# A change to a kernel

A Trainium2 kernel in raw Bass. Each change is traced through the code before it is run; then its result is given, and at the end why.

## The inputs

From the reference program:

~~~python
kernel_name = 'mk_flamingo_gated_d4_seqx_r8_5f686c'
~~~

The reference program's inputs, by name, type and shape:

~~~text
x: float32 [8, 128, 512]
ctx_4096: float32 [8, 128, 512]
mask_BxSxS2_bk0: bool [8, 128, 128]
g_xattn: float32 [4]
g_ffn: float32 [4]
L0_xattn_position_bias: float32 [32, 128, 128]
L0_xattn_ln_weight: float32 [512]
L0_xattn_w_q: float32 [4096, 512]
L0_xattn_w_k: float32 [4096, 512]
L0_xattn_w_v: float32 [4096, 512]
L0_xattn_w_out: float32 [512, 4096]
L0_ffn_W_base: float32 [512, 512]
L0_ffn_b_base: float32 [512]
L0_ffn_W_router: float32 [8, 512]
L0_ffn_A_stack: float32 [8, 16, 512]
L0_ffn_B_stack: float32 [8, 512, 16]
L1_xattn_Wq: float32 [1536, 512]
L1_xattn_Wk: float32 [384, 512]
L1_xattn_Wv: float32 [384, 512]
L1_xattn_Wo: float32 [512, 1536]
L1_ffn_W_base: float32 [512, 512]
L1_ffn_b_base: float32 [512]
L1_ffn_W_gate: float32 [8, 512]
L1_ffn_A: float32 [8, 16, 512]
L1_ffn_B: float32 [8, 512, 16]
L2_xattn_Wq: float32 [512, 512]
L2_xattn_bq: float32 [512]
L2_xattn_Wk: float32 [512, 512]
L2_xattn_bk: float32 [512]
L2_ffn_weight_q: int32 [512, 512]
L2_ffn_scale: float32 [512, 8]
L2_ffn_zp: float32 [512, 8]
L2_ffn_bias: float32 [512]
L3_xattn_Wq: float32 [512, 512]
L3_xattn_bq: float32 [512]
L3_xattn_Wk: float32 [512, 128]
L3_xattn_bk: float32 [128]
L3_xattn_Wv: float32 [512, 128]
L3_xattn_bv: float32 [128]
L3_xattn_Wo: float32 [512, 512]
L3_xattn_bo: float32 [512]
L3_ffn_w_gate: float32 [256, 512]
L3_ffn_s_wgate: float32 [256]
L3_ffn_w_up: float32 [256, 512]
L3_ffn_s_wup: float32 [256]
L3_ffn_w_down: float32 [512, 256]
L3_ffn_s_wdown: float32 [512]
L3_ffn_inv_gate: float32 [512]
L3_ffn_inv_up: float32 [512]
L3_ffn_inv_inter: float32 [256]
~~~

## The kernel

This version passes the check below. Parts that the changes do not touch are left out, as marked.

~~~python
from contextlib import ExitStack
import concourse.bass as bass
from concourse import mybir
F32 = mybir.dt.float32
F32R = mybir.dt.float32r
BF16 = mybir.dt.bfloat16
U8 = mybir.dt.uint8
U32 = mybir.dt.uint32
I32 = mybir.dt.int32
ALU = mybir.AluOpType
ACT = mybir.ActivationFunctionType
AX_X = mybir.AxisListType.X
P = 128
NB = 8
D = 512
# ... lines 16 to 42 left out
def build(nc, A, out):
    with ExitStack() as ctx:
# ... lines 45 to 54 left out
        x_res = sb(ctx, "x_res", [P, NB, D])
# ... lines 56 to 60 left out
        stat = sb(ctx, "stat", [P, NB, 6])
# ... lines 62 to 256 left out
        def _(sp):
# ... lines 258 to 268 left out
            for k in range(NPAIR):
                sp.dma_start(x_res[:, 2 * k:2 * k + 2, :], x_dram[:, 2 * k:2 * k + 2, :]).then_inc(S(f"x{k}_loaded"), 16)
# ... lines 271 to 355 left out
            with sp.Fori(0, NB) as b:
                sp.wait_ge(S("res"), NB * L3F + b + 1)
                sp.dma_start(out_dram[:, b, :], x_res[:, b, :]).then_inc(S("stored"), 16)
            sp.wait_ge(S("stored"), 16 * NB)
        @block.gpsimd
        def _(pool):
# ... lines 362 to 384 left out
                split("k", p + 2)
            with pool.Fori(0, NHP - 2) as p:
                weights(p)
            split("v", NHP - 1)
            split("o", NHP - 2)
            split("o", NHP - 1)
            def rsqrt(n):
                pool.wait_ge(S("var_ready"), n + 1)
                pool.tensor_tensor(rstd[:, 0:2], ve[:, 0:2], neg_half[:, 0:2], ALU.pow).then_inc(S("rstd_ready"), 1)
            def add_bias(L, i, t):
                for j in range(2):
                    pool.wait_ge(S("res"), NB * L + 2 * i + j - 1)
                    pool.tensor_tensor(xb[:, j, :], x_res[:, 2 * i + j, :], t[:], ALU.add).then_inc(S("xb_ready"), 1)
            rsqrt(0)
            pool.wait_ge(S("tb_ready"), 1)
            def ffn_pool(L, t):
                def body(i, last):
                    add_bias(L, i, t)
                    if L != L2F:
                        rsqrt(NPAIR * (L - 1) + i + 1)
                    elif not last:
                        rsqrt(NPAIR * (L - 1) + i + 2)
                return body
            def rest(parts, raw, name, n=1, c0=0, c1=DC):
                pool.wait_ge(S(name + "_hi"), n)
                for c in range(c0, c1):
                    e = pool.tensor_tensor(parts[1][:, c, :], raw[:, c, :], parts[0][:, c, :].bitcast(F32), ALU.subtract)
                if c1 == DC:
                    e.then_inc(S(name + "_lo"), 1)
            def context_rest(n):
                rest(cTpp, cTp, "cT", n + 1)
                pool.drain().then_inc(S("cT_used"), 1)
            def x1_end():
                pool.wait_ge(S("ffn_out"), NB)
                context_rest(0)
                rest(wq1, wq1_raw, "wq1", 1, 3, DC)
            pairs_split(pool, ffn_pool(L0F, tb["f0"]), nothing, lambda: rest(wq1, wq1_raw, "wq1", 1, 0, 3), x1_end)
            def x1_pool(i, last):
                rsqrt(NPAIR * (L1X - 1) + i + 1)
                if not last:
                    context_rest(i + 1)
            pairs_ahead(pool, x1_pool)
            def x2_end():
                context_rest(NPAIR)
                rest(wk2, raw2["k"], "wk2", 1, 2, DC)
            def x2_weights():
                rest(wq2, raw2["q"], "wq2")
                rest(wk2, raw2["k"], "wk2", 1, 0, 2)
            pairs_split(pool, ffn_pool(L1F, tb["f1"]), nothing, x2_weights, x2_end)
            context_rest(NPAIR + 1)
            def x2_pool(i, last):
                rsqrt(NPAIR * (L2X - 1) + i + 1)
                if not (isinstance(i, int) and i + 2 >= NPAIR):
                    context_rest(NPAIR + i + 2)
            pairs_split(pool, x2_pool, nothing, nothing, nothing)
            rest(w2, zp2, "w2")
            pool.wait_ge(S("res"), NB * (L2X + 1))
            pool.memset(kmask[:], 1.0)
            pool.memset(vbd[:], 0.0)
            pool.drain()
            pool.affine_select(out=kmask[:], in_=kmask[:], compare_op=ALU.is_ge, fill=0.0, base=0,
                               pattern=[[-HD3, 2], [-2 * HD3, KV3 // 2]], channel_multiplier=1)
            pool.drain()
            pool.affine_select(out=kmask[:], in_=kmask[:], compare_op=ALU.is_ge, fill=0.0, base=HD3 - 1,
                               pattern=[[HD3, 2], [2 * HD3, KV3 // 2]], channel_multiplier=-1).then_inc(S("kmask_ready"), 1)
            rsqrt(NPAIR * (L2F - 1) + 1)
            pairs_ahead(pool, ffn_pool(L2F, tb["f2"]))
            def f3_rsqrt(n):
                pool.wait_ge(S("f3_var"), n + 1)
                pool.tensor_tensor(rstd[:, 2:4], ve[:, 2:4], neg_half[:, 2:4], ALU.pow).then_inc(S("f3_rstd"), 1)
            def f3_smooth(n, j, w):
                pool.wait_ge(S("f3_xh"), 2 * n + j + 1)
                pool.tensor_tensor(xs[:, j, w, :], xh[:, j, :], inv3[:, w, :], ALU.mult).then_inc(S("f3_xs"), 1)
            pool.wait_ge(S("f3_ld"), 9 * 16)
            pool.wait_ge(S("tb_ready"), 2)
            def x3_pool(i, first, last):
                for u in range(U3):
                    pool.wait_ge(S("x3_rs"), U3 * i + u + 1)
                    pool.tensor_tensor(p3[:, u % 3, 0:4], p3[:, u % 3, 0:4],
                                       rs[:, u % 3, 0:4].unsqueeze(2).to_broadcast([P, 4, P]),
# ... lines 465 to 471 stand in the diff
                    if u >= G3 and not first:
                        f3_smooth(i - 1, (u - G3) // 2, u % 2)
            x3_pool(0, True, False)
            with pool.Fori(1, NPAIR - 1) as i:
                x3_pool(i, False, False)
            x3_pool(NPAIR - 1, False, True)
            f3_rsqrt(NPAIR - 1)
            for j in range(2):
                for w in range(2):
                    f3_smooth(NPAIR - 1, j, w)
            def f3_add(i):
                for j in range(2):
                    pool.wait_ge(S("f3_yd"), 2 * i + j + 2)
                    pool.tensor_tensor(x_res[:, 2 * i + j, :], x_res[:, 2 * i + j, :], yd[:, j, :], ALU.add).then_inc(S("res"), 1)
            pairs(pool, f3_add)
        @block.scalar
        def _(act):
            for c in range(DC):
                act.wait_ge(S(f"c{c}_loaded"), 16)
                act.activation(cT[0][:, c, :], c_raw[:, c, :], ACT.Copy).then_inc(S("c_hi"), 1)
            def round_w(m, n, used, count):
                act.wait_ge(S(f"w{m}_ld"), 16 * (n + 1))
                if used:
                    act.wait_ge(S(used), count)
                act.activation(w_part[m][0][:], w_stage[m][:], ACT.Copy).then_inc(S(f"w{m}_hi"), 1)
            def store_unit(p, par, u, order):
                act.wait_ge(S("pj"), UNITS * p + order + 1)
                src = bank(order % 2)
                if u < 8:
                    t = qT if u < 4 else kT
                    h, half = (u % 4) // 2, u % 2
                    act.activation(t[:, par, h, half * 512:(half + 1) * 512], src, ACT.Copy).then_inc(S("pj_out"), 1)
                else:
                    v = u - 8
                    act.activation(vA[:, par, 2 * v:2 * v + 2, :], src.rearrange("p (b n) -> p b n", b=2),
                                   ACT.Copy).then_inc(S("pj_out"), 1)
            round_w("k", 0, None, 0)
            act.wait_ge(S("c_lo"), DC)
            for u in range(4, 8):
                store_unit(0, 0, u, u - 4)
            round_w("v", 0, None, 0)
            round_w("q", 0, None, 0)
            for u in range(8, 12):
                for b in (2 * (u - 8), 2 * (u - 8) + 1):
                    act.wait_ge(S("xw_ready"), b + 1)
                    act.activation(xT[0][:, :, b * P:(b + 1) * P], xw[b % 4], ACT.Copy).then_inc(S("x_hi"), 1)
                store_unit(0, 0, u, u - 4)
            act.wait_ge(S("g_loaded"), 48)
            act.activation(gates[:], gates[:], ACT.Tanh).then_inc(S("gates_ready"), 1)
            round_w("k", 1, "pj", 4)
            act.wait_ge(S("xr_used"), NB)
            for u in range(4):
                store_unit(0, 0, u, u + 8)
            round_w("q", 1, "pj", 12)
            def exps(p, g):
                act.wait_ge(S("m_ready"), 4 * p + g + 1)
                for t in range(4):
                    e = act.activation(sA[:, g % 2, t, :], sA[:, g % 2, t, :], ACT.Exp, bias=nmA[:, g % 2, t:t + 1],
                                       scale=-1.0, accum_out=smA[:, g % 2, t:t + 1])
                e.then_inc(S("e_done"), 1)
            def store_pT(p, g):
                act.wait_ge(S("tp"), 4 * p + g + 1)
                act.activation(pTA[:, g % 2, :], bank(4), ACT.Copy).then_inc(S("pT_ready"), 1)
            def store_at(p, g):
                act.wait_ge(S("pv"), 4 * p + g + 1)
                act.activation(atT[0][:, g // 2, (g % 2) * 512:(g % 2 + 1) * 512], bank(5), ACT.Copy)\
                   .then_inc(S("at_hi"), 1)
            def head_pair(p, par, proj, last_q):
                def unit(u):
                    if proj:
                        store_unit(p + 1, 1 - par, u, u)
                unit(0)
                exps(p, 0)
                unit(1)
                if proj:
                    round_w("v", p + 1, "pj", UNITS * p + 12)
                    round_w("o", p, "o_done", NB * p + 1)
                store_pT(p, 0)
                unit(2)
                exps(p, 1)
# ... lines 552 to 760 left out
        def _(pe):
# ... lines 762 to 805 left out
            def head_pair(p, par, hold=False, last=False):
# ... lines 807 to 829 left out
                def out_products(p, b0, b1):
                    for b in range(b0, b1):
# ... lines 832 to 1034 left out
            def x2_product(w, t, b0, done):
                for oc in range(DC):
                    mm = split_product(bank(b0 + oc // 2)[:, (oc % 2) * PT2:(oc % 2 + 1) * PT2],
                                       lambda l, c: w[l][:, c, oc * P:(oc + 1) * P], lambda r, c: t[r][:, c, :])
                    if oc % 2 == 1:
                        mm.then_inc(S(done), 1)
# ... lines 1041 to 1092 left out
            def x3_pe(i, first, last):
# ... lines 1094 to 1128 left out
                if not first:
# ... lines 1130 to 1163 left out
                        mm = pe.transpose(bank(j)[:, c * P:(c + 1) * P], iq[:, j, c * P:(c + 1) * P], ident[:])
                    mm.then_inc(S("f3_itr"), 1)
                pe.wait_ge(S("f3_yd"), 2 * i + 1)
                for j in range(2):
                    pe.wait_ge(S("f3_iT"), 2 * i + j + 1)
                    for c in range(IC3):
                        mm = pe.matmul(bank(6 + j), iT[:, j, c, :], wd3[:, c, :], start=c == 0, stop=c == IC3 - 1)
                    mm.then_inc(S("f3_out"), 1)
            turn_xn(L0F, 0)
            ffn_pe(L0F, "f0")
            pe.wait_ge(S("wkv1_lo"), 2)
            pairs_ahead(pe, x1_pe)
            ffn_pe(L1F, "f1")
            pe.wait_ge(S("wq2_lo"), 1)
            x2_queries(0)
            pe.wait_ge(S("wk2_lo"), 1)
            pe.wait_ge(S("res"), NB * L2X)
            x2_keys(0)
            pairs_ahead(pe, x2_pe)
            pe.wait_ge(S("w2_lo"), 1)
            pairs_ahead(pe, f2_pe)
            pe.wait_ge(S("x3_ld"), 7 * 16)
            pe.wait_ge(S("res"), NB * L3X)
            x3_keys_values(0)
            x3_pe(0, True, False)
            with pe.Fori(1, NPAIR - 1) as i:
                x3_pe(i, False, False)
            x3_pe(NPAIR - 1, False, True)
            pe.wait_ge(S("f3_ld"), 9 * 16)
            pe.sem_inc(S("f3_yd"), 1)
            f3_turn(0)
            f3_gate_up(0)
            pe.wait_ge(S("res"), NB * L3F)
            with pe.Fori(0, NPAIR - 1) as i:
                f3_turn(i + 1)
                f3_gate_up(i + 1)
                f3_down(i)
            f3_down(NPAIR - 1)
        @block.vector
        def _(dve):
            dve.sem_inc(S("at_lo"), 1)
            dve.sem_inc(S("o_added"), 2)
            for c in range(DC):
                dve.wait_ge(S("c_hi"), c + 1)
                dve.tensor_tensor(cT[1][:, c, :], c_raw[:, c, :], cT[0][:, c, :].bitcast(F32),
                                  ALU.subtract).then_inc(S("c_lo"), 1)
            for b in range(NB):
                if b % 2 == 0:
                    dve.wait_ge(S(f"x{b // 2}_loaded"), 16)
                dve.bn_stats(stat[:, b, :], x_res[:, b, :])
            dve.drain()
            for b in range(NB):
                dve.bn_aggr(mv[:, b, :], stat[:, b, :])
            dve.drain()
            dve.tensor_scalar(ve[:], mv[:, :, 1], EPS, None, ALU.add)
            dve.drain()
            dve.reciprocal(rv[:], ve[:])
            dve.drain()
            dve.tensor_tensor(ms[:], mv[:, :, 1], rv[:], ALU.mult)
            dve.drain()
            dve.tensor_scalar(ms[:], ms[:], EPS, None, ALU.add).then_inc(S("a_var"), 1)
            dve.wait_ge(S("a_rstd"), 1)
            for b in range(NB):
                dve.tensor_scalar(x_res[:, b, :], x_res[:, b, :], mv[:, b, 0:1], rstd[:, b:b + 1], ALU.subtract, ALU.mult)
                dve.drain()
                dve.tensor_scalar(xr[:, b, :], x_res[:, b, :], rr[:, b:b + 1], None, ALU.mult).then_inc(S("xr_ready"), 1)
            dve.wait_ge(S("g_loaded"), 48)
            def x_lo(b):
                dve.wait_ge(S("x_hi"), b + 1)
                dve.tensor_tensor(xT[1][:, :, b * P:(b + 1) * P], xw[b % 4], xT[0][:, :, b * P:(b + 1) * P].bitcast(F32),
                                  ALU.subtract).then_inc(S("x_split"), 1)
            for b in range(NB):
                dve.wait_ge(S("xr_used"), b + 1)
                if b >= 4:
                    dve.wait_ge(S("x_split"), b - 3)
                dve.tensor_tensor(xw[b % 4], bank(4 + b % 2).rearrange("p (c t) -> p c t", c=DC),
                                  ln_w[:].unsqueeze(2).to_broadcast([P, DC, P]), ALU.mult).then_inc(S("xw_ready"), 1)
                if b >= 1:
                    x_lo(b - 1)
            x_lo(NB - 1)
# ... lines 1244 to 1251 stand in the diff
                    dve.bn_aggr(mv[:, k + j, :], stat[:, k + j, :])
                dve.drain()
                dve.tensor_scalar(ve[:, k:k + 2], mv[:, k:k + 2, 1], EPS, None, ALU.add).then_inc(S(done), 1)
            def ln_apply(n, b0):
                dve.wait_ge(S("rstd_ready"), n + 1)
                if not (isinstance(n, int) and n == 0):
                    dve.wait_ge(S("tr"), 2 * n)
                for j in range(2):
                    dve.tensor_scalar(xn[:, j, :], x_res[:, b0 + j, :], mv[:, j, 0:1], rstd[:, j:j + 1],
                                      ALU.subtract, ALU.mult).then_inc(S("xn_ready"), 1)
            def head_pair(p, par, it, hold=False, last=False):
                def scores(g):
                    s, h, hb = sA[:, g % 2], g // 2, g % 2
                    if g == 0:
                        dve.wait_ge(S(f"pb{par}_ld"), 16 * (it + 1))
                    dve.wait_ge(S("s_done"), 4 * p + g + 1)
                    dve.tensor_tensor(s, bank(2 + g % 2).rearrange("p (t k) -> p t k", t=4),
                                      pbias[:, par, h, :].unsqueeze(1).to_broadcast([P, 4, P]), ALU.add)\
                       .then_inc(S("s_added"), 1)
                    dve.drain()
                    for t in range(4):
                        e = dve.tensor_tensor_reduce(out=s[:, t, :], in0=s[:, t, :], in1=madd[:, 4 * hb + t, :], scale=-1.0,
                                                     scalar=0.1 * BIG, op0=ALU.add, op1=ALU.min,
                                                     accum_out=nmA[:, g % 2, t:t + 1])
                    e.then_inc(S("m_ready"), 1)
                def norm(g):
                    dve.wait_ge(S("e_done"), 4 * p + g + 1)
                    dve.tensor_scalar(rsA[:, g % 2], smA[:, g % 2], SUM_FLOOR, None, ALU.max)
                    dve.drain()
                    dve.reciprocal(rsA[:, g % 2], rsA[:, g % 2])
                    dve.drain()
                    for t in range(4):
                        e = dve.tensor_scalar(sA[:, g % 2, t, :], sA[:, g % 2, t, :], rsA[:, g % 2, t:t + 1], None, ALU.mult)
                    e.then_inc(S("p_ready"), 1)
                def rest(g):
                    dve.wait_ge(S("at_hi"), 4 * p + g + 1)
                    at = slice((g % 2) * 512, (g % 2 + 1) * 512)
                    dve.tensor_tensor(atT[1][:, g // 2, at], bank(5), atT[0][:, g // 2, at].bitcast(F32), ALU.subtract)\
                       .then_inc(S("at_lo"), 1)
                def add_out(p, b):
                    dve.wait_ge(S("o_done"), NB * p + b + 2)
                    dve.tensor_tensor(x_res[:, b, :], bank(6 + b % 2), x_res[:, b, :], ALU.add).then_inc(S("o_added"), 1)
                if last:
                    scores(0)
                    scores(1)
                    add_out(p - 1, 0)
                    norm(0)
                    add_out(p - 1, 1)
                    add_out(p - 1, 2)
                    norm(1)
                    add_out(p - 1, 3)
                    scores(2)
                    rest(0)
                    add_out(p - 1, 4)
                    add_out(p - 1, 5)
                    norm(2)
                    add_out(p - 1, 6)
                    add_out(p - 1, 7)
                    scores(3)
                    rest(1)
                    norm(3)
                    rest(2)
                else:
                    scores(0)
                    norm(0)
                    for g in range(1, 4):
                        scores(g)
                        norm(g)
                        rest(g - 1)
                if last:
                    def begin_sum(b):
                        dve.scalar_tensor_tensor(out=x_res[:, b, :], in0=x_res[:, b, :], scalar=gates[:, 0:1],
                                                 in1=x_raw[:, b, :], op0=ALU.mult, op1=ALU.add)
                    dve.wait_ge(S("x_again"), 32)
                    for b in range(NB // 2):
                        begin_sum(b)
                    rest(3)
                    for b in range(NB // 2, NB):
                        begin_sum(b)
                    dve.drain()
                    for b in range(NB):
                        dve.wait_ge(S("o_done"), NB * p + b + 2)
                        dve.scalar_tensor_tensor(out=x_res[:, b, :], in0=bank(6 + b % 2), scalar=gates[:, 0:1],
                                                 in1=x_res[:, b, :], op0=ALU.mult, op1=ALU.add).then_inc(S("res"), 1)
                        if b == 3:
                            ln_stats(0)
# ... lines 1338 to 1354 left out
            def next_stats(i):
                ln_stats(2 * i + 2 if not isinstance(i, int) else (2 * i + 2) % NB)
# ... lines 1357 to 1367 left out
            def update(i, j, src, gate, add):
                dve.scalar_tensor_tensor(out=x_res[:, 2 * i + j, :], in0=src, scalar=gates[:, gate:gate + 1], in1=add,
# ... lines 1370 to 1418 left out
            def x1_dve(i, last):
# ... lines 1420 to 1470 left out
                for kv in range(KV1):
                    row_max(kv, 0)
                    row_max(kv, 1)
                    norm(kv, 0)
                    norm(kv, 1)
                    probs_lo(kv, 0)
                    if kv + 1 < KV1:
                        queries_lo(kv + 1, 0, 2)
                    probs_lo(kv, 1)
                    attended(kv)
                    if kv + 1 < KV1:
                        queries_lo(kv + 1, 2, NCH)
                dve.wait_ge(S("x1_pv"), 8 * i + 8)
                next_apply(L1X, i)
                for j in range(2):
                    dve.wait_ge(S("x1_out"), 2 * i + j + 1)
                    update(i, j, bank(6 + j), 1, x_res[:, 2 * i + j, :])
                    if j == 0:
                        next_lo(L1X, i, last)
            def x2_keys(i):
                for c in range(DC):
                    if c % 2 == 0:
                        dve.wait_ge(S("k2_mm"), 2 * i + c // 2 + 1)
                    dve.tensor_scalar(k2[:, c, :], bank(4 + c // 2)[:, (c % 2) * PT2:(c % 2 + 1) * PT2], bk2[:, c:c + 1], None,
                                      ALU.add).then_inc(S("k2_ready"), 1)
            def x2_dve(i, last):
                next_stats(i)
                next_apply(L2X, i)
                for j in range(2):
                    dve.wait_ge(S("x2_s"), 2 * i + j + 1)
                    dve.tensor_reduce(nm[:, j, 0:1], bank(6 + j)[:, 0:P], AX_X, ALU.max, negate=True).then_inc(S("x2_max"), 1)
                for j in range(2):
                    dve.wait_ge(S("x2_e"), 2 * i + j + 1)
                    recip_scale(j, 1)
                    dve.tensor_scalar(p2[:, j, :], p2[:, j, :], rs[:, j, 0:1], None, ALU.mult).then_inc(S("x2_p"), 1)
                next_lo(L2X, i, last)
                if not last:
                    x2_keys(i + 1)
                for j in range(2):
                    dve.wait_ge(S("x2_out"), 2 * i + j + 1)
                    update(i, j, bank(6 + j), 2, x_res[:, 2 * i + j, :])
            def f2_dve(i, last):
                next_apply(L2F, i)
                for j in range(2):
                    dve.wait_ge(S("f2_out"), 2 * i + j + 1)
                    dve.wait_ge(S("xb_ready"), 2 * NB + 2 * i + j + 1)
                    update(i, j, bank(4 + j), 6, xb[:, j, :])
                    if not last:
                        part_lo(L2F, i + 1, j)
                        if j == 0:
                            next_stats(i + 1)
            def scales(dst, inv, amax):
                dve.drain()
                dve.tensor_scalar(dst, amax, 1.0 / QMAX, 1e-8, ALU.mult, ALU.max)
                dve.drain()
                dve.reciprocal(inv, dst)
                dve.drain()
            def f3_apply(i):
                dve.wait_ge(S("f3_rstd"), i + 1)
                for j in range(2):
                    dve.tensor_scalar(xh[:, j, :], x_res[:, 2 * i + j, :], mv[:, 2 + j, 0:1], rstd[:, 2 + j:3 + j],
                                      ALU.subtract, ALU.mult).then_inc(S("f3_xh"), 1)
            def f3_max(i, j, w):
                dve.wait_ge(S("f3_xs"), 4 * i + 2 * j + w + 1)
                dve.tensor_reduce(am[:, j, w:w + 1], xs[:, j, w, :], AX_X, ALU.max, apply_absolute_value=True)
            def f3_scales(i):
                scales(xsc[:, i], rsc[:], am[:])
            def f3_round(i):
                for j in range(2):
                    for w in range(2):
                        dve.tensor_scalar(qs[:, i, j, w, :], xs[:, j, w, :], rsc[:, j, w:w + 1], ROUND, ALU.mult, ALU.add)
            def x3_dve(i, first, last):
                dve.wait_ge(S("kv3_mm"), 2 * i + 1)
                for j in range(2):
                    dve.scalar_tensor_tensor(out=kbd[:, j], in0=bank(4)[:, j * P:(j + 1) * P].unsqueeze(1).to_broadcast([P, KV3, P]),
                                             scalar=bk3[:, 0:1], in1=kmask[:].rearrange("p o h -> p (o h)").unsqueeze(2)
                                             .to_broadcast([P, KV3, P]),
                                             op0=ALU.add, op1=ALU.mult).then_inc(S("kv3_ready"), 1)
                dve.wait_ge(S("kv3_mm"), 2 * i + 2)
                for j in range(2):
# ... lines 1551 to 1556 stand in the diff
                                      AX_X, ALU.max, negate=True).then_inc(S("x3_max"), 1)
                def sums(u, h):
                    dve.wait_ge(S("x3_e"), 2 * (U3 * i + u) + h + 1)
                    k = slice(4 * h, 4 * h + 4)
                    r = dve.reciprocal(rs[:, u % 3, k], sm[:, u % 3, k])
                    if h == 0:
                        r.then_inc(S("x3_rs"), 1)
                    else:
                        dve.drain()
                        dve.tensor_tensor(p3[:, u % 3, k], p3[:, u % 3, k], rs[:, u % 3, k].unsqueeze(2).to_broadcast([P, 4, P]),
                                          ALU.mult).then_inc(S("x3_p1"), 1)
                def attended(j):
                    dve.wait_ge(S("x3_pv"), U3 * i + G3 * (j + 1))
                    dve.tensor_copy(y3[:, j], bank(6 + j).rearrange("p (g t) -> p g t", g=G3)).then_inc(S("y3_ready"), 1)
                def updated(i, j):
                    dve.wait_ge(S("x3_out"), 2 * i + j + 1)
                    dve.wait_ge(S("xb_ready"), 3 * NB + 2 * i + j + 1)
                    update(i, j, bank(6 + j), 3, xb[:, j, :])
                def between(u):
                    if u == 0 and not first:
# ... lines 1577 to 1586 stand in the diff
                    if u > G3 and not first:
                        f3_max(i - 1, (u - G3 - 1) // 2, (u - G3 - 1) % 2)
                row_max(0, 0)
                row_max(0, 1)
                row_max(1, 0)
                sums(0, 0)
                row_max(1, 1)
                sums(0, 1)
                sums(1, 0)
                for u in range(U3):
                    if u == G3:
                        attended(0)
                    if u + 2 < U3:
                        row_max(u + 2, 0)
                    if u + 1 < U3:
                        sums(u + 1, 1)
                    if u + 2 < U3:
                        row_max(u + 2, 1)
                        sums(u + 2, 0)
                    between(u)
                    if u == G3 + 2:
                        updated(i, 0)
                attended(1)
                if last:
                    f3_clip(0)
                if not first:
                    f3_max(i - 1, 1, 1)
                    f3_scales(i - 1)
                    f3_round(i - 1)
                if last:
                    updated(i, 1)
            def f3_clip(i):
                if not (isinstance(i, int) and i == 0):
                    dve.wait_ge(S("f3_tr"), 4 * i)
                for j in range(2):
                    for w in range(2):
                        dve.tensor_scalar(qc[:, j, w, :], qs[:, i, j, w, :], ROUND + QMAX, ROUND - QMAX, ALU.min, ALU.max)\
                           .then_inc(S("f3_q"), 1)
            def f3_gates(i):
                for j in range(2):
                    dve.wait_ge(S("f3_gu"), 2 * i + j + 1)
                    for w in range(2):
                        e = dve.scalar_tensor_tensor(out=gu[:, j, w, :], in0=bank(4 + j)[:, w * I3:(w + 1) * I3],
                                                     scalar=xsc[:, i, j, w:w + 1], in1=sgu3[:, w, :], op0=ALU.mult, op1=ALU.mult)
                    e.then_inc(S("f3_g"), 1)
            def f3_swiglu(i):
                dve.wait_ge(S("f3_e"), 2 * i + 2)
                dve.tensor_scalar(sg[:], eg[:], 1.0, None, ALU.add)
                dve.drain()
                dve.reciprocal(sg[:], sg[:])
                for w in range(2):
                    dve.drain()
                    dve.tensor_tensor(sg[:], sg[:], gu[:, :, w, :], ALU.mult)
                dve.drain()
                dve.tensor_scalar(ih[:], sg[:], SWIGLU_LIMIT, -SWIGLU_LIMIT, ALU.min, ALU.max)
                dve.drain()
                dve.tensor_tensor(it_[:], ih[:], invi[:].unsqueeze(1).to_broadcast([P, 2, I3]), ALU.mult)
                dve.drain()
                dve.tensor_reduce(ami[:], it_[:], AX_X, ALU.max, apply_absolute_value=True)
            def f3_quantise(i):
                scales(isc[:, i], iri[:], ami[:])
                for j in range(2):
                    dve.tensor_scalar(iq[:, j, :], it_[:, j, :], iri[:, j:j + 1], ROUND, ALU.mult, ALU.add)
                dve.drain()
                for j in range(2):
                    dve.tensor_scalar(iq[:, j, :], iq[:, j, :], ROUND + QMAX, ROUND - QMAX, ALU.min, ALU.max)\
                       .then_inc(S("f3_iq"), 1)
            def f3_products(i):
                for j in range(2):
                    if not (isinstance(i, int) and i == 0):
                        dve.wait_ge(S("res"), NB * L3F + 2 * i + j - 1)
                    dve.wait_ge(S("f3_out"), 2 * i + j + 1)
                    dve.scalar_tensor_tensor(out=yd[:, j, :], in0=bank(6 + j), scalar=isc[:, i, j:j + 1], in1=sd3[:],
                                             op0=ALU.mult, op1=ALU.mult).then_inc(S("f3_yd"), 1)
            ffn_dve(L0F, 4, 2.0)
            pairs_ahead(dve, x1_dve)
            ffn_dve(L1F, 5, 1.0)
            dve.wait_ge(S("wkq2_ld"), 64)
            dve.tensor_scalar(bq2[:], bq2[:], float(D) ** -0.5, None, ALU.mult).then_inc(S("bias_scaled"), 1)
            dve.wait_ge(S("f2_ld"), 16 * (1 + 4 * DC))
# ... lines 1667 to 1689 left out
            ln_stats(NB - 2, 2, "f3_var")
# ... lines 1691 to 1715 left out
    I = {k: np.asarray(v) for k, v in inputs.items()}
# ... lines 1717 to 1764 left out
~~~

## The check

Each version is built for the chip and then run in the instruction-level simulator with its race detector on. The run must end, and the outputs must be finite and agree with the reference within bounds. A version can fail by a data race, a semaphore race, a deadlock, NaN or inf, wrong values, a read of memory that it has not written, or a refusal by the build. The simulator fills memory that was never written with NaN and refuses most reads of bytes that still belong to an earlier tile.

## Change 1, to the kernel above

~~~diff
--- before.py
+++ after.py
@@ -465,7 +465,7 @@
                                        ALU.mult).then_inc(S("x3_p0"), 1)
                     if u == 2:
                         add_bias(L3X, i, tb["x3"])
-                    if u == 3 and not first:
+                    if u == 1 and not first:
                         f3_rsqrt(i - 1)
                     if u == 4 and not last:
                         rsqrt(NPAIR * (L3X - 1) + i + 1)
@@ -1244,8 +1244,8 @@
             dve.wait_ge(S("m_loaded"), 16)
             dve.tensor_scalar(madd[:], mask_raw, -1.0, BIG, ALU.add, ALU.mult)
             dve.drain()
-            def ln_stats(b0, k=0, done="var_ready"):
-                for j in range(2):
+            def ln_stats(b0, k=0, done="var_ready", j0=0):
+                for j in range(j0, 2):
                     dve.bn_stats(stat[:, k + j, :], x_res[:, b0 + j, :])
                 dve.drain()
                 for j in range(2):
@@ -1551,6 +1551,10 @@
                     dve.tensor_tensor(vbd[:, j, :].rearrange("p (h n) -> p h n", n=KV3_ROW)[:, :, 0:HD3],
                                       bank(5)[:, j * P:(j + 1) * P].rearrange("p (h n) -> p h n", n=HD3),
                                       bv3[:].rearrange("p (h n) -> p h n", n=HD3), ALU.add).then_inc(S("kv3_ready"), 1)
+                if not first:
+                    dve.bn_stats(stat[:, 2, :], x_res[:, 2 * i - 2, :])
+                if not last:
+                    ln_stats(2 * i + 2)
                 def row_max(u, h):
                     dve.wait_ge(S("x3_s"), 2 * (U3 * i + u) + h + 1)
                     dve.tensor_reduce(nm[:, u % 3, 4 * h:4 * h + 4], banks2[2 - u % 2][:, h, :].rearrange("p (h k) -> p h k", h=4),
@@ -1577,10 +1581,8 @@
                         updated(i - 1, 1)
                     if u == 1 and not first:
                         dve.drain()
-                        ln_stats(2 * i - 2, 2, "f3_var")
-                    if u == 2 and not last:
-                        ln_stats(2 * i + 2)
-                    if u == 3 and not first:
+                        ln_stats(2 * i - 2, 2, "f3_var", 1)
+                    if u == 2 and not first:
                         f3_apply(i - 1)
                     if u == 4 and not last:
                         next_apply(L3X, i)
~~~

### Trace

1. The hunks in order.
 - Pool, x3_pool: `f3_rsqrt(i - 1)` goes from u==3 to u==1. It waits `f3_var`, reads ve[:,2:4], writes rstd[:,2:4] and raises `f3_rstd`.
 - `ln_stats` gains `j0=0`, so its bn_stats loop may skip row 0. The bn_aggr loop still does both rows.
 - x3_dve, after the vbd writes: `bn_stats(stat[:, 2, :], x_res[:, 2 * i - 2, :])` if not first, then `ln_stats(2 * i + 2)` if not last (stat/mv rows 0-1, ve[:,0:2], `var_ready`).
 - between(u): u==1 keeps the drain and calls ln_stats with j0=1. The u==2 ln_stats is gone, and f3_apply goes from u==3 to u==2.

2. Constants. `f3_smooth(i - 1, (u - G3) // 2, u % 2)` must cover j,w in 2x2, and `x3_pv` reaches U3*i + 2*G3, so G3=4 and U3=8. NB=8 gives NPAIR=4. Both x3 streams have 8 units per pair, and first means i=0.

3. Hunk 1: can Pool now block too early? At u==1 of pair i it waits f3_var >= i, after raising x3_p0 for units 0 and 1. DVE raises f3_var in between(1), after row_max(3,0), sums(2,1), row_max(3,1) and sums(3,0). DVE therefore needs x3_e of unit 3, half 0, before Pool does unit 2. Unit 3 uses slot 3%3=0 of p3, whose earlier user is unit 0, and Pool has finished its part of unit 0. The other condition is that PE and ACT do not handle unit 2's transposes before unit 3's first exponential. The bodies of x3_pe and the ScalarE x3 code are left out. The former slack was one unit larger (f3_smooth at u=4 waits on between(3), with p0 of unit 4 already done). The printed lines show no cycle, and the point stays open.

4. Hunk 1, buffers. Does writing rstd[:,2:4] at u==1 overtake f3_apply(i-2), which reads it? Pool's f3_smooth(i-2, 1, 1) in the previous trip waited f3_xh >= 2(i-2)+2, raised by those very reads, so the write is ordered. For n=0 there is no earlier reader.

5. f3_apply at u==2 on DVE waits f3_rstd >= i, and Pool's u==1 supplies it after between(1), which DVE has passed. It writes xh. The last readers, f3_smooth(i-2), raised f3_xs to 4(i-2)+4, and DVE waited for that in f3_max(i-2,1,1) at the end of the previous trip. That overwrite is safe.

6. Moved ln_stats(2i+2). At i=0 it reads x_res rows 2 and 3, last updated in f2_dve(1). PE waits `res` >= NB*L3X before x3_keys_values(0), and DVE has waited kv3_mm, so those updates have completed. For i=1 and i=2 the rows are 4,5 and 6,7, written in the same earlier layer. The overwritten mv[:,0:2] was last read by the previous apply on DVE itself. Pool's earlier read of ve[:,0:2] finished before rstd_ready, for which the previous ln_apply waited. The var_ready count still rises once per pair and rsqrt still waits at u==4. Nothing in this move loses an order.

7. ln_stats with j0=1: is stat row 2 written before its bn_aggr? The early bn_stats wrote it, and the drain inside ln_stats lies between. On the last trip (i=3) the moved ln_stats is absent, but the u==1 drain still stands. Row 3 reads x_res[:, 2i-1], updated at between(0); the retained `dve.drain()` at u==1 orders it.

8. The early bn_stats reads x_res[:, 2i-2], which is `updated(i - 1, 0)` of the previous trip, run at u == G3+2 = 6. What stands between write and read on the same engine? In the old place, the u==1 drain stood between; the new line has none before it.

9. Middle trips. Going from i=1 to i=2: after updated(1,0) at u=6, x3_dve(1) is not first, so it runs f3_max and f3_scales(0). `scales` begins with `dve.drain()`, so at i=2 the write has completed before the read. From i=2 to i=3 the same call gives the drain.

10. First trip, i=0 to i=1. x3_dve(0, True, ...) at u=6: row_max and sums(8) fall out of range; sums(7,1), with its drain, comes before between(6) and `updated(0, 0)`. Then u=7: no row_max, no sums, and between(7) skips f3_max because first holds. Next is attended(1), a wait on x3_pv and a copy of bank 7. `if not first` skips f3_max, f3_scales and f3_round, and last is false. x3_dve(1) then does the kv3_mm waits, two kbd products and two vbd adds, and bn_stats of x_res[:, 0, :]. No drain lies on this path, and ln_stats' own drain comes after the read.

11. Do the waits on that path prove updated(0,0) complete? A wait on something that itself waited for that `res` increment would do it. x3_pv = 8 concerns bank 7, whereas the update read bank 6. kv3_mm = 3 and 4 concern banks 4 and 5. Pool's add_bias(L3X,1), which does wait on this `res`, runs at u==2 of pair 1, later than the read. PE must not overwrite bank 6 until the update has read it, but that belongs to pair 1's products. The PE lines around keys_values are left out; no printed line puts a `res` wait before kv3_mm 3.

12. Is queue order enough? The Trainium skill's VectorE page says the engine's pipeline flush does not make a same-engine read-after-write safe, with stale values seen when no semaphore lies between. It also says one intervening op removed the measured staleness. Here five ops intervene, so silicon would likely return right numbers. That is timing, though, and not an order a race detector can count. The kernel places a drain or a semaphore chain at such pairs: `dve.drain()` before the old f3 stats, and drains between bn_stats and bn_aggr. In the attention tail, ln_stats(0) at b==3 follows waits on o_done, but the PE lines behind them are left out.

13. Weighing. Most moves are ordered by drains or counts. The riskiest new access is bn_stats on x_res[:,0,:] at i=1, a read of updated(0,0)'s output with neither drain nor visible semaphore chain, on every schedule. Second is the tighter Pool wait at u==1, only possible as a deadlock through unseen lines. Values would probably be right if nothing flagged it. The forecast is a data race at the first looped pair, with some doubt because an unseen PE wait could supply the order.

Verdict before the run: it fails with a data race (chance of passing: 36 in 100).

### Result

The version failed with a data race.

~~~text
RaceCondition: Single-core race (core 0)
READ(x_res) without proper synchronization with prior op WRITE(x_res) which is DVE instruction #2146, but this READ is only synchronized with DVE instructions through #2145.
Prior Instruction I-8237 : DVE TensorScalarPtr wait:S[xb_ready]>=25 out=[dt.float32@x_res_set:[[4096, 128], [1, 512]]] in=[dt.float32@banks3_set:[[1024, 128], [1, 512]], dt.float32@gates_set+3:[[8, 128], [1, 1]], dt.float32@xb_set:[[1024, 128], [1, 512]]] op0=AluOpType.mult reverse0=False op1=AluOpType.add reverse1=False apply_transpose=False is_tensor_scalar_addr=False is_scalar_tensor_tensor=True is_tensor_tensor_scan=False negate_second_output=False  update:S[res]++1
Current Instruction I-8257 : DVE BNStats out=[dt.float32@stat_set+12:[[48, 128], [1, 6]]] in=[dt.float32@x_res_set:R[DVE_tmp_8264][[4096, 128], [1, 512]]] 
~~~

## Trying a fix

Step 10 found it: xb_ready>=25 is 3*8+1, so the prior write is `updated(0, 0)`, #2146; stat_set+12 is row 2 of six, the early `bn_stats`, ordered only through #2145. A drain directly before that read orders every trip; only row 2 lacks one.

~~~diff
--- before.py
+++ after.py
@@ -1553,4 +1553,5 @@
                                       bv3[:].rearrange("p (h n) -> p h n", n=HD3), ALU.add).then_inc(S("kv3_ready"), 1)
                 if not first:
+                    dve.drain()
                     dve.bn_stats(stat[:, 2, :], x_res[:, 2 * i - 2, :])
                 if not last:
~~~

The drain makes `updated(0, 0)` complete before the early `bn_stats` at i=1; on later trips it adds to the one in `scales`. It changes no semaphore count and takes no space. Row 3 keeps the drain at u==1, and the moved `ln_stats` reads rows long finished. The risk left is Pool's earlier wait on `f3_var`, which could close a cycle through left-out PE or ScalarE lines; a cycle looks unlikely. Chance of passing: 88 in 100.

The patched version passed the check.

The run confirms that the drain removes the race and that the Pool wait at u == 1 does not deadlock; the patched version was not run on a chip. The drain orders the row-2 read after `updated(0, 0)`, so the fault is cured and the change is kept whole. It orders more than the fault needs: at i=2 and i=3 `scales` already supplies the order, yet the read now also waits for the later `f3_round`, kbd and vbd writes.

## Why change 1 failed

The rule: on VectorE, queue order does not make a read after a write safe; a drain or a semaphore must order the two. The Trainium skill's VectorE page gives the first part and names a semaphore as a remedy, and its PSUM page says that a drain waits for the engine to go fully idle. Before the change, the drain at u == 1 protected this read on every trip. A stale value on a chip looks unlikely but is not excluded (not run).

The trace in hindsight. The forecast was right. Steps 8 to 11 decided it, and step 10 was the deciding one. One remark is too broad: step 4 says that for n=0 there is no earlier reader of rstd[:,2:4], but the opening DVE loop reads `rstd[:, b:b + 1]` for every b; those reads lie whole layers earlier, so nothing turns on it. Step 11 left a PE `res` wait open because those lines are left out; the message settles that no such wait orders the read. Step 3's deadlock doubt also rested on left-out PE and ScalarE lines; the patched version keeps `f3_rsqrt(i - 1)` at u == 1 and ends, so that second-ranked fault did not appear.

To carry over. When a read on VectorE is moved ahead of a drain, follow the path from its same-engine writer on the first loop trip separately, since branches such as `if not first` may skip the drain that covers the other trips.
